# A change to a kernel

A Trainium2 kernel in Tile. Each change is traced through the code before it is run; then its result is given, and at the end why.

## The inputs

The reference program's inputs, by name, type and shape:

~~~text
x: float32 [32, 64, 1024]
itok_B_0_15: int32 [32]
itok_B_3_7: int32 [32]
L0_cond_weights: float32 [16, 64, 64]
L0_ffn_weight: float32 [1024, 1024]
L0_ffn_lora_A: float32 [8, 1024, 16]
L0_ffn_lora_B: float32 [8, 16, 1024]
L0_ffn_gw1: float32 [32, 1024]
L0_ffn_gb1: float32 [32]
L0_ffn_ln_gamma: float32 [32]
L0_ffn_ln_beta: float32 [32]
L0_ffn_gw2: float32 [8, 32]
L0_ffn_gb2: float32 [8]
L1_cond_weight: float32 [8, 1024, 1024]
L1_ffn_w_gate: float32 [2752, 1024]
L1_ffn_w_up: float32 [2752, 1024]
L1_ffn_w_down: float32 [1024, 2752]
~~~

## The kernel

This version passes the check below. Parts that the changes do not touch are left out, as marked.

~~~python
from contextlib import ExitStack
import numpy as np
import concourse.bass as bass
import concourse.tile as tile
from concourse import mybir
from concourse.bass import ds
from concourse._compat import with_exitstack
F32 = mybir.dt.float32
F16 = mybir.dt.float16
F8 = mybir.dt.float8e4
I32 = mybir.dt.int32
AF = mybir.ActivationFunctionType
ALU = mybir.AluOpType
AX = mybir.AxisListType
PSUM = bass.MemoryType.PSUM
DRAM = bass.MemoryType.DRAM
B, S, D = 32, 64, 1024
N = B * S
P = 128
KB = D // P
TB = 512
NTB = N // TB
NE, R = 8, 16
GH = 4 * NE
CAP = float(int(3.0 * N / NE))
NL = 8
SLOTS = 17
E0, EN = 3, 5
I = 2752
NBLK = I // P
NJ = NBLK // 2
EPS = 1e-5
XS = 64.0
WS = 1024.0
DS = 1.0 / WS
PS_ = 1.0 / (XS * WS)
TWS = 8.0
LBS = XS * WS / TWS / R
# ... lines 39 to 58 left out
):
    nc = tc.nc
    V, A, G, T, SY = nc.vector, nc.scalar, nc.gpsimd, nc.tensor, nc.sync
    const = ctx.enter_context(tc.tile_pool(name="const", bufs=1))
    big = ctx.enter_context(tc.tile_pool(name="big", bufs=8))
    stp = ctx.enter_context(tc.tile_pool(name="stp", bufs=4))
    dram = ctx.enter_context(tc.tile_pool(name="dram", bufs=1, space=DRAM))
    x1d = dram.tile([KB // 2, NTB, P, 2, TB], F32, name="x1d")
    y1d = [dram.tile([SLOTS * P + N, w], F16, name=f"y1d{i}") for i, w in enumerate((1024, 512, 512))]
    y1e = dram.tile([SLOTS * P + TB, 512], F16, name="y1e")
    qgd = [dram.tile([P, 7 * 512], F8, name=f"qgd{i}") for i in range(NBLK)]
    qdd = [dram.tile([P, NJ * P], F8, name=f"qdd{i}") for i in range(28)]
    qpd = [dram.tile([P, 4 * P], F8, name=f"qpd{i}") for i in range(4)]
    pos_i = const.tile([1, B], I32, name="pos_i")
    sle_i = const.tile([1, 2, SLOTS], I32, name="sle_i")
    wru_i = const.tile([1, B], I32, name="wru_i")
    pru_i = const.tile([1, B], I32, name="pru_i")
    rare_i = const.tile([1, 1], I32, name="rare_i")
    ones32 = const.tile([P, P], F32, name="ones32")
    V.memset(ones32, 1.0)
    NACC = 44
    acc = const.tile([P, 3, NACC], F32, name="acc")
    V.memset(acc, 0.0)
    thr = const.tile([P, 8], F32, name="thr")
    wmp = ExitStack()
    lwp = wmp.enter_context(tc.tile_pool(name="lwp", bufs=1, side="right"))
    lbs = lwp.tile([P, 2, D], F16, name="lbs")
    tws = lwp.tile([P, 2, N], F16, name="tws")
    def split(hi, lo, src, scale, hi_eng=None, lo_eng=None):
        A.activation(hi, src, AF.Copy, scale=scale)
        (lo_eng or V).scalar_tensor_tensor(lo, src, scale, hi, ALU.mult, ALU.subtract)
    pvals = {}
    def pos_val(eng, b):
        if (eng, b) not in pvals:
            src, top = (pru_i, SLOTS * P + b * S) if eng is SY else (pos_i, min(b * P + S, SLOTS * P - S))
            pvals[(eng, b)] = eng.value_load(src[0:1, b : b + 1], min_val=0, max_val=top)
        return pvals[(eng, b)]
    y0 = {}
    psB = ctx.enter_context(tc.tile_pool(name="psB", bufs=8, space=PSUM))
    l0 = ExitStack()
    l0c = l0.enter_context(tc.tile_pool(name="l0c", bufs=1))
    l0s = l0.enter_context(tc.tile_pool(name="l0s", bufs=3))
    l0g = l0.enter_context(tc.tile_pool(name="l0g", bufs=1))
    agf = l0c.tile([P, KB, 160], F32, name="agf")
    c64 = l0c.tile([P, 1], F32, name="c64")
    V.memset(c64, XS)
    crow = l0c.tile([1, B], I32, name="crow")
    tabf = stp.tile([P, 16, S], F32, tag="st", name="tabf")
    tab = l0c.tile([P, 16, 2, S], F16, name="tab")
    tabw = tab.rearrange("p e h d -> p (e h d)")
    blk = l0c.tile([P, B // 2, 2, P], F16, name="blk")
    V.memset(blk, 0.0)
    ags = l0c.tile([P, KB, 2, 160], F16, name="ags")
    eyes = l0c.tile([P, P], F32, name="eyes")
    gv = l0c.tile([P, 3 * GH + NE * GH + NE], F32, name="gv")
    tmp = l0c.tile([P, N // P, 160], F32, name="tmp")
    NT = N // P
    gb1 = gv[:, 0:GH]
    gam = gv[:, GH : 2 * GH]
    bet = gv[:, 2 * GH : 3 * GH]
    gw2 = gv[:, 3 * GH : 3 * GH + NE * GH].rearrange("p (e j) -> p e j", j=GH)
    gb2 = gv[:, 3 * GH + NE * GH :]
    oh1 = l0g.tile([P, NT, NE], F32, name="oh1")
    oh2 = l0g.tile([P, NT, NE], F32, name="oh2")
    p1 = l0g.tile([P, NT], F32, name="p1")
    p2 = l0g.tile([P, NT], F32, name="p2")
    desc = l0g.tile([P, NE], F32, name="desc")
    for e in range(NE):
        G.memset(desc[:, e : e + 1], float(NE - e))
    epst = l0g.tile([P, 1], F32, name="epst")
    G.memset(epst, EPS)
    def router(t0, nt):
        sh = [P, nt, GH]
        s3 = [P, nt, NE]
        def g(shape, nm):
            return l0s.tile(shape, F32, tag=f"r_{nm}", name=f"{nm}_{t0}", bufs=1)
        bc = lambda v, n: v.unsqueeze(2).to_broadcast([P, nt, n])
        bm = lambda v, n: v.unsqueeze(1).to_broadcast([P, nt, n])
        h = g(sh, "h")
        V.tensor_tensor(h, tmp[:, t0 : t0 + nt, 128:160], bm(gb1, GH), ALU.add)
        mu = g([P, nt], "mu")
        V.tensor_reduce(mu, h, AX.X, ALU.add)
        V.tensor_scalar(mu, mu, 1.0 / GH, None, ALU.mult)
        V.tensor_tensor(h, h, bc(mu, GH), ALU.subtract)
        sq = g(sh, "sq")
        V.tensor_tensor(sq, h, h, ALU.mult)
        var = g([P, nt], "var")
        V.tensor_reduce(var, sq, AX.X, ALU.add)
        yield
        A.activation(var, var, AF.Sqrt, bias=epst, scale=1.0 / GH)
        V.reciprocal(var, var)
        V.tensor_tensor(h, h, bc(var, GH), ALU.mult)
        V.tensor_tensor(h, h, bm(gam, GH), ALU.mult)
        V.tensor_tensor(h, h, bm(bet, GH), ALU.add)
        V.tensor_scalar(h, h, 0.0, None, ALU.max)
        yield
        pr = g([P, nt, NE, GH], "pr")
        V.tensor_tensor(
            pr,
            h.unsqueeze(2).to_broadcast([P, nt, NE, GH]),
            gw2.unsqueeze(1).to_broadcast([P, nt, NE, GH]),
            ALU.mult,
        )
        ga = g(s3, "ga")
        V.tensor_reduce(ga, pr, AX.X, ALU.add)
        V.tensor_tensor(ga, ga, bm(gb2, NE), ALU.add)
        yield
        key = g(s3, "key")
        def top(src, o):
            v = g([P, nt], "v" + o.name[:3])
            V.tensor_reduce(v, src, AX.X, ALU.max)
            V.tensor_tensor(key, src, bc(v, NE), ALU.is_ge)
            V.tensor_tensor(key, key, bm(desc, NE), ALU.mult)
            kv = g([P, nt], "kv")
            V.tensor_reduce(kv, key, AX.X, ALU.max)
            V.tensor_tensor(o[:, t0 : t0 + nt, :], key, bc(kv, NE), ALU.is_equal)
            return v
        v1 = top(ga, oh1)
        g2 = g(s3, "g2")
        V.scalar_tensor_tensor(g2, oh1[:, t0 : t0 + nt, :], -3.0e38, ga, ALU.mult, ALU.add)
        v2 = top(g2, oh2)
        V.tensor_tensor(p2[:, t0 : t0 + nt], v2, v1, ALU.subtract)
    def down(q):
        tb = q // 4
        y = y0[tb]
        cols = slice((q % 4) * P, (q % 4) * P + P)
        pg = psB.tile([P, 2, 160], F32, tag="ps", name=f"pg{q}")
        for k in range(KB):
            T.matmul(pg, y[0][:, k, cols], ags[:, k, :, :], start=(k == 0), stop=False)
            T.matmul(pg[:, 0, :], y[1][:, k, cols], ags[:, k, 0, :], start=False, stop=(k == KB - 1))
        t2 = l0s.tile([P, 160], F32, tag="t2", name=f"t2_{q}")
        A.activation(t2, pg[:, 1, :], AF.Copy, scale=PS_)
        V.scalar_tensor_tensor(tmp[:, q, :], pg[:, 0, :], PS_, t2, ALU.mult, ALU.add)
    def slot_table():
        def t(nm, n=B, dt=F32):
            return l0g.tile([B, n], dt, name=f"s_{nm}")
        def total(v, n, nm):
            ps = psB.tile([P, n], F32, tag="ps", name=f"sp_{nm}")
            T.matmul(ps[0:B], ones32[0:B, 0:B], v, start=True, stop=True)
            return ps[0:B]
        idr_i, idc_i, idcs = t("idr_i", dt=I32), t("idc_i", 1, I32), t("idcs", idc.shape[1])
        SY.dma_start(idr_i, ids.to_broadcast([B, B]))
        SY.dma_start(idc_i, ids.rearrange("o b -> b o"))
        SY.dma_start(idcs, idc)
        low, lowt = idcs[:, 0:B], idcs[:, B : 2 * B]
        bat, sl = idcs[0:1, 2 * B : 3 * B], idcs[:, 3 * B :]
        yield
        idr, idk = t("idr"), t("idk", 1)
        V.tensor_copy(idr, idr_i)
        V.tensor_copy(idk, idc_i)
        eq, m1, m2 = t("eq"), t("m1"), t("m2")
        V.tensor_scalar(eq, idr, idk, None, ALU.is_equal)
        V.tensor_tensor(m1, eq, low, ALU.mult)
        rkp = total(m1, B, "rk")
        rkc = t("rkc", 1)
        V.tensor_tensor(m2, eq, lowt, ALU.mult)
        V.tensor_reduce(rkc, m2, AX.X, ALU.add)
        yield
        rk = t("rk", B + 1)
        V.tensor_copy(rk[:, 0:B], rkp)
        V.tensor_copy(rk[:, B : B + 1], rkc)
        hi_, half, ev = t("hi_", B + 1, I32), t("half", B + 1), t("ev", B + 1)
        V.tensor_copy(hi_, rk)
        V.tensor_scalar(hi_, hi_, 1, None, ALU.bitwise_and)
        V.tensor_copy(half, hi_)
        V.tensor_scalar(ev, half, -1.0, 1.0, ALU.mult, ALU.add)
        evc = ev[:, B : B + 1]
        V.tensor_scalar(m1, low, evc, None, ALU.mult)
        sep = total(m1, B, "se")
        sec = t("sec", 1)
        V.tensor_tensor(m2, lowt, ev[:, 0:B], ALU.mult)
        V.tensor_reduce(sec, m2, AX.X, ALU.add)
        yield
        m3, m4 = t("m3"), t("m4", SLOTS)
        V.tensor_scalar(m3, rk[:, 0:B], -1.0, rkc, ALU.add, ALU.is_equal)
        V.scalar_tensor_tensor(m3, m3, sec, eq, ALU.mult, ALU.mult)
        sop = total(m3, B, "so")
        V.tensor_tensor(idk, idk, evc, ALU.mult)
        V.tensor_scalar(m4, sl, sec, idk, ALU.is_equal, ALU.mult)
        sfp = total(m4, SLOTS, "sf")
        yield
        r = slice(0, 1)
        pf, so, rare, mx, sf = (t(nm, n)[r] for nm, n in (("pf", B), ("so", B), ("rare", 1), ("mx", 1), ("sf", SLOTS)))
        V.tensor_tensor(so, sop[r], half[r, 0:B], ALU.mult)
        V.tensor_tensor(pf, sep[r], ev[r, 0:B], ALU.mult)
        V.tensor_tensor(pf, pf, so, ALU.add)
        V.scalar_tensor_tensor(pf, pf, 2.0, half[r, 0:B], ALU.mult, ALU.add)
        V.tensor_scalar(pf, pf, float(S), float(SLOTS * P - S), ALU.mult, ALU.min)
        V.tensor_copy(pos_i, pf)
        V.tensor_reduce(rare, ev[r, 0:B], AX.X, ALU.add)
        V.tensor_scalar(rare, rare, float(SLOTS), None, ALU.is_gt)
        V.tensor_scalar(so, idr[r], float(E0), None, ALU.is_lt)
        V.tensor_reduce(mx, so, AX.X, ALU.max)
        V.tensor_tensor(rare, rare, mx, ALU.max)
        V.tensor_copy(rare_i, rare)
        V.tensor_tensor(so, bat, pf, ALU.subtract)
        V.scalar_tensor_tensor(pf, so, rare, pf, ALU.mult, ALU.add)
        V.tensor_copy(pru_i, pf)
        V.tensor_scalar(wru_i, idr[r], 256.0, None, ALU.mult)
        V.tensor_scalar(sf, sfp[r], 256.0, -256.0 * E0, ALU.mult, ALU.add)
        V.tensor_scalar(sle_i[:, 0, :], sf, 0.0, None, ALU.max)
        V.tensor_scalar(sle_i[:, 1, :], sf, 0.0, 256.0 * EN, ALU.max, ALU.add)
    def abs_step(i):
        if i < 2 * NBLK:
            s_ = stp.tile([P, 4, 256], F32, tag="st", name=f"ab{i}")
            SY.dma_start(s_, gu[i // 2, :, (i % 2) * 4 : (i % 2) * 4 + 4])
            for m in range(2):
                v = s_[:, :, m * P : m * P + P]
                A.activation(v, v, AF.Abs, accum_out=acc[:, m, i : i + 1])
        elif i == 2 * NBLK:
            s_ = stp.tile([P, KB, P], F32, tag="st", name=f"ab{i}")
            SY.dma_start(s_, gut)
            for m in range(2):
                v = s_[:, :, m * 64 : m * 64 + 64]
                A.activation(v, v, AF.Abs, accum_out=acc[:, m, i : i + 1])
        elif i < 2 * NBLK + 25:
            op, h = divmod(i - 2 * NBLK - 1, 6)
            s_ = stp.tile([P, 8, P], F32, tag="st", name=f"ab{i}")
            if h < 5:
                SY.dma_start(s_, wq[op, :, h * 8 : h * 8 + 8, :])
                A.activation(s_, s_, AF.Abs, accum_out=acc[:, 2, op * 5 + h : op * 5 + h + 1])
            else:
                SY.dma_start(s_[:, 0:4, :], wq[op, :, 40:44, :])
                v = s_[:, 0:4:2, :]
                A.activation(v, v, AF.Abs, accum_out=acc[:, 2, 20 + op : 21 + op])
                v = s_[0:64, 1:4:2, :]
                A.activation(v, v, AF.Abs, accum_out=acc[0:64, 2, 24 + op : 25 + op])
    def tw_block(tb):
        pt = psB.tile([P, 4, P], F32, tag="ps", name=f"pt{tb}")
        for t in range(4):
            T.transpose(pt[:, t, :], tmp[:, tb * 4 + t, 0:128], eyes)
        sl_ = slice(tb * TB, tb * TB + TB)
        pf_ = pt.rearrange("p a b -> p (a b)")
        split(tws[:, 0, sl_], tws[:, 1, sl_], pf_, 1.0)
    wpool = wmp.enter_context(tc.tile_pool(name="wpool", bufs=2, side="right"))
    xtp = wmp.enter_context(tc.tile_pool(name="xtp", bufs=2, side="right"))
    wm = {}
    def load_wm(op):
        wm[op] = wpool.tile([P, 2, KB, 256], F16, tag="wm", name=f"wm{op}")
        for k in (0, 4):
            wf = stp.tile([P, 4, 256], F32, tag="st", name=f"wf{op}_{k}")
            SY.dma_start(wf, wmain[op, :, k : k + 4])
            yield
            split(wm[op][:, 0, k : k + 4], wm[op][:, 1, k : k + 4], wf, WS)
            yield
    def main_steps(op, o, tb):
        ps = psB.tile([P, TB], F32, tag="ps", name=f"ps{op}_{o}_{tb}")
        oc = slice(o * P, o * P + P)
        first = True
        for wh, yh in ((0, 0), (1, 0), (0, 1)):
            for k in range(KB):
                T.matmul(ps, wm[op][:, wh, k, oc], y0[tb][yh][:, k, :], start=first, stop=False)
                first = False
                yield ps
    def main_mm(op, o, tb):
        for ps in main_steps(op, o, tb):
            pass
        return ps
    def lora_mm(ps, op, o, tb):
        oc = slice(op * 256 + o * P, op * 256 + o * P + P)
        tk = slice(tb * TB, tb * TB + TB)
        for i, (wh, yh) in enumerate(((0, 0), (1, 0), (0, 1))):
            T.matmul(ps, lbs[:, wh, oc], tws[:, yh, tk], start=False, stop=(i == 2))
    xtiles = {}
    def finish(ps, op, o, tb):
        if o == 0:
            xtiles[tb] = xtp.tile([P, 2, TB], F32, tag="xt", name=f"xt{op}_{tb}")
            SY.dma_start(xtiles[tb], xt[op, tb])
        xx = xtiles[tb]
        V.scalar_tensor_tensor(xx[:, o, :], ps, PS_, xx[:, o, :], ALU.mult, ALU.add)
        if o == 1:
            G.dma_start(x1d[op, tb], xx)
            hl = xtp.tile([P, 2, 2, TB], F16, tag="hl", name=f"hl{op}_{tb}")
            split(hl[:, 0], hl[:, 1], xx, XS)
            eng = V
            for j in range(TB // S):
                pv = pos_val(eng, tb * (TB // S) + j)
                eng.tensor_copy(xsl[op][:, :, :, ds(pv, S)], hl[:, :, :, j * S : j * S + S])
    bb = nc.cur_bb.bb.instructions
    seen = [len(bb)]
    last_of = {}
    def strict():
        for ins in bb[seen[0] :]:
            e = ins.engine
            if e in (T.engine, V.engine, A.engine, G.engine, SY.engine):
                if e in last_of:
                    tc.add_manual_dep(
                        ins,
                        last_of[e],
                        mybir.DependencyInfo(mybir.DependencyClass.NoSync, mybir.DependencyReason.DATA),
                        reason="strict",
                    )
                last_of[e] = ins.name
        seen[0] = len(bb)
    NQ = B // 2
    xf, xh = {}, {}
    POOL_LO = (6, 8, 10, 12, 14)
    def fetch(q):
        if q < NQ:
            xf[q] = l0s.tile([P, D], F32, tag="xf", name=f"xf{q}", bufs=4)
            SY.dma_start(xf[q], x[q])
    def split_x(q):
        if q >= NQ:
            return
        h = xh[q] = l0s.tile([P, 2, D], F16, tag="xh", name=f"xh{q}")
        A.activation(h[:, 0, :], xf[q], AF.Copy, scale=XS)
        if q in POOL_LO:
            G.tensor_tensor(xf[q], xf[q], c64.to_broadcast([P, D]), ALU.mult)
            G.tensor_tensor(h[:, 1, :], xf[q], h[:, 0, :], ALU.subtract)
        else:
            V.scalar_tensor_tensor(h[:, 1, :], xf[q], XS, h[:, 0, :], ALU.mult, ALU.subtract)
    def mix(q):
        tb = q // 4
        if q % 4 == 0:
            y0[tb] = [big.tile([P, KB, TB], F16, tag="big", name=f"y0_{tb}_{i}") for i in range(2)]
        y, h = y0[tb], xh[q]
        cols = slice((q % 4) * P, (q % 4) * P + P)
        for g in range(2):
            pc = psB.tile([P, 4, P], F32, tag="ps", name=f"pc{q}_{g}")
            for t in range(4):
                tt = slice((g * 4 + t) * P, (g * 4 + t) * P + P)
                T.matmul(pc[:, t, :], h[:, 0, tt], blk[:, q, 0, :], start=True, stop=False)
                T.matmul(pc[:, t, :], h[:, 0, tt], blk[:, q, 1, :], start=False, stop=False)
                T.matmul(pc[:, t, :], h[:, 1, tt], blk[:, q, 0, :], start=False, stop=True)
            split(y[0][:, g * 4 : g * 4 + 4, cols], y[1][:, g * 4 : g * 4 + 4, cols], pc, DS)
    order = [(op, o, tb) for op in range(2) for tb in range(NTB) for o in range(2)]
    order += [
        (op, o, tb) for op, tbs in ((2, (0, 1)), (3, (0, 1)), (3, (2, 3)), (2, (2, 3))) for tb in tbs for o in range(2)
    ]
    LA = 6
    ahead = []
    def ahead_steps():
        for u in order[:LA]:
            for n, ps in enumerate(main_steps(*u)):
                if n == 0:
                    ahead.append((ps, u))
                yield
    fill = ahead_steps()
    def run(gen, n=1):
        for _ in range(n):
            next(gen, None)
    SY.dma_start(tabf, w0)
    SY.dma_start(crow, cond)
    fetch(0)
    fetch(1)
    V.tensor_scalar(crow, crow, 7, None, ALU.logical_shift_left)
    split(tab[:, :, 0, :], tab[:, :, 1, :], tabf, WS)
    for q in range(NQ):
        for h in range(2):
            b = 2 * q + h
            cv = G.value_load(crow[0:1, b : b + 1], min_val=0, max_val=15 * P)
            pr = slice(h * S, h * S + S)
            G.tensor_copy(
                blk[pr, q, :, h * S : h * S + S], tabw[pr, ds(cv, P)].rearrange("p (h d) -> p h d", h=2)
            )
    SY.dma_start(agf, ag)
    fetch(2)
    split_x(0)
    split_x(1)
    SY.dma_start(gv, gvec.to_broadcast([P, gv.shape[1]]))
    wm0, table = load_wm(0), slot_table()
    ai, routers = 0, []
    for q in range(NQ):
        fetch(q + 3)
        if q == 1:
            SY.dma_start(eyes, eye)
            run(wm0)
        if q == 2:
            run(table)
        split_x(q + 2)
        mix(q)
        if q == 0:
            split(ags[:, :, 0, :], ags[:, :, 1, :], agf, WS)
        else:
            down(q - 1)
        if q and q % 4 == 0:
            routers.append(router(q - 4, 4))
        if routers:
            run(routers[-1])
        if q in (2, 3, 4):
            run(wm0)
        if q >= 4:
            run(table)
        if q >= 6:
            run(fill, 6)
        if q == 9:
            lbf = stp.tile([P, D], F32, tag="st", name="lbf")
            SY.dma_start(lbf, lb)
        if q == 11:
            split(lbs[:, 0, :], lbs[:, 1, :], lbf, LBS)
    down(NQ - 1)
    for _ in router(NQ - 4, 4):
        pass
    run(fill, 40)
    A.activation(p2, p2, AF.Exp)
    V.tensor_scalar(p1, p2, 1.0, None, ALU.add)
    V.reciprocal(p1, p1)
    V.tensor_tensor(p2, p2, p1, ALU.mult)
    cn = l0g.tile([P, 2, NE], F32, name="cn")
    V.tensor_reduce(cn[:, 0, :], oh1.rearrange("p t e -> p e t"), AX.X, ALU.add)
    V.tensor_reduce(cn[:, 1, :], oh2.rearrange("p t e -> p e t"), AX.X, ALU.add)
    cp = psB.tile([P, 2 * NE], F32, tag="ps", name="cp")
    T.matmul(cp, ones32, cn.rearrange("p k e -> p (k e)"), start=True, stop=True)
    run(fill, 12)
    al = l0g.tile([P, 2, NE], F32, name="al")
    V.tensor_scalar(al.rearrange("p k e -> p (k e)"), cp, CAP, TWS, ALU.is_le, ALU.mult)
    b3 = lambda v: v.unsqueeze(1).to_broadcast([P, NT, NE])
    c3 = lambda v: v.unsqueeze(2).to_broadcast([P, NT, NE])
    for o, p_, k in ((oh1, p1, 0), (oh2, p2, 1)):
        V.tensor_tensor(o, o, c3(p_), ALU.mult)
        V.tensor_tensor(o, o, b3(al[:, k, :]), ALU.mult)
    V.tensor_tensor(oh1, oh1, oh2, ALU.add)
    for tb in range(NTB):
        tv = tmp[:, tb * 4 : tb * 4 + 4, 0:128].rearrange("p t (e r) -> p t e r", r=R)
        V.tensor_tensor(
            tv, tv, oh1[:, tb * 4 : tb * 4 + 4, :].unsqueeze(3).to_broadcast([P, 4, NE, R]), ALU.mult
        )
    for tb in range(NTB):
        tw_block(tb)
        if tb == 0:
            run(fill, LA * 24)
    strict()
    def scales():
        sm = const.tile([P, 3], F32, name="sm")
        V.tensor_reduce(sm, acc, AX.X, ALU.add)
        tp = psB.tile([P, 3], F32, tag="ps", name="tp")
        T.matmul(tp, ones32, sm, start=True, stop=True)
        V.tensor_scalar(thr[:, 5:8], tp, 1.0 / (I * D), None, ALU.mult)
        tv = const.tile([P, 3], F32, name="tv")
        V.tensor_scalar(tv, thr[:, 5:8], EPS, 0.5, ALU.add, ALU.mult)
        V.tensor_copy(thr3[:, 0:3], tv)
        V.tensor_scalar(thr3[:, 3:6], tv, -1.0, None, ALU.mult)
        V.tensor_tensor(gsc, thr[:, 5:6], thr[:, 6:7], ALU.mult)
        V.tensor_scalar(gsc, gsc, 1.0 / XS, None, ALU.mult)
        V.tensor_scalar(fsc, thr[:, 7:8], -1.0 / XS, None, ALU.mult)
    thr3 = const.tile([P, 6], F32, name="thr3")
    gsc = const.tile([P, 1], F32, name="gsc")
    fsc = const.tile([P, 1], F32, name="fsc")
    wk = {}
    def load_w1(c, k):
        pool, tag = (
            (wkx, "wkx") if (c, k) in ((0, 6), (0, 7), (2, 0), (2, 1))
            else (big2 if (c, k) in ((1, 0), (1, 1), (2, 2), (2, 3)) else big, "big")
        )
        t = pool.tile([P, 2, EN, 256], F16, tag=tag, name=f"wk{c}_{k}")
        wk[(c, k)] = t
        for e, n in ((0, 3), (3, EN - 3)):
            s_ = stp.tile([P, n, 256], F32, tag="st", name=f"w1s{c}_{k}_{e}")
            SY.dma_start(s_, w1[c, k, :, E0 + e : E0 + e + n])
            split(t[:, 0, e : e + n], t[:, 1, e : e + n], s_, WS)
    l0.close()
    xslp = ExitStack()
    xpool = xslp.enter_context(tc.tile_pool(name="xslp", bufs=1))
    wkx = xslp.enter_context(tc.tile_pool(name="wkx", bufs=2))
    xsl = []
    for op in range(4):
        t = xpool.tile([P, 2, 2, SLOTS * P], F16, name=f"xsl{op}")
        G.memset(t.rearrange("p a b c -> p (a b c)").bitcast(F32), 0.0)
        xsl.append(t)
    for ps, u in ahead:
        lora_mm(ps, *u)
        finish(ps, *u)
    run(load_wm(1), 4)
    es = []
    for n_, u in enumerate(order[LA:]):
        op, o, tb = u
        if (op, o) == (1, 0) and tb in (0, 3):
            run(load_wm(2 + tb // 3), 4)
        ps = main_mm(*u)
        lora_mm(ps, *u)
        finish(ps, *u)
        if n_ == 0:
            rare_v = nc.values_load(rare_i[0:1, 0:1], min_val=0, max_val=1)
        for _ in range(4):
            abs_step(ai)
            ai += 1
        if n_ < SLOTS:
            es.append([
                T.value_load(sle_i[0:1, h, n_ : n_ + 1], min_val=h * EN * 256, max_val=(h * EN + EN - 1) * 256)
                for h in range(2)
            ])
    KS = (0, 1, 2, 3, 6, 7, 4, 5)
    for k in KS:
        load_w1(0, k)
    wmp.close()
    YD = ((y1d[0], 0), (y1d[0], 512), (y1d[1], 0), (y1d[2], 0))
    big2 = ctx.enter_context(tc.tile_pool(name="big2", bufs=2, side="right"))
    qsp = ctx.enter_context(tc.tile_pool(name="qsp", bufs=4, side="right"))
    ffa = ctx.enter_context(tc.tile_pool(name="ffa", bufs=2, side="right"))
    cd = ExitStack()
    cdp = cd.enter_context(tc.tile_pool(name="cdp", bufs=2, side="right"))
    def quant(dst, src, m, tag, shape):
        a = ffa.tile(shape, F8, tag="qa", name=f"qa{tag}")
        ins = V.tensor_scalar(a, src, thr3[:, m : m + 1], None, ALU.is_gt, saturate=False)
        if tag[0] == "d":
            tc.keep_in_program_order(ins)
        V.scalar_tensor_tensor(dst, src, thr3[:, 3 + m : 4 + m], a, ALU.is_lt, ALU.subtract, saturate=False)
    A11, A12, A22, S1, S2, S3, S4 = range(7)
    def left_sums(q, a21, only=None):
        sums = (
            (S1, a21, q[A22], ALU.add),
            (S2, q[S1], q[A11], ALU.subtract),
            (S3, q[A11], a21, ALU.subtract),
            (S4, q[A12], q[S2], ALU.subtract),
        )
        for d, a, b, op in sums if only is None else sums[only : only + 1]:
            a, b = (q[v] if isinstance(v, int) else v for v in (a, b))
            ins = G.tensor_tensor(q[d], a, b, op, saturate=False)
            if only is not None:
                tc.keep_in_program_order(ins)
    qg, qx, sp_last = {}, {}, [None]
    def quant_gu(i, h):
        if i not in qg:
            qg[i] = qsp.tile([P, 7, 512], F8, tag="qs", name=f"qg{i}")
            qx[i] = ffa.tile([P, 512], F8, tag="qx", name=f"qx{i}")
        q, a21 = qg[i], qx[i]
        s_ = stp.tile([P, 4, 256], F32, tag="st", name=f"gs{i}_{h}")
        sp_last[0] = SY.dma_start(s_, gu[i, :, h * 4 : h * 4 + 4])
        for m, d in ((0, q[:, A11 + h]), (1, q[:, A22] if h else a21)):
            quant(d.rearrange("p (k o) -> p k o", o=P), s_[:, :, m * P : m * P + P], m, f"g{i}_{h}_{m}", [P, 4, P])
        if h == 1:
            left_sums([q[:, j] for j in range(7)], a21)
            G.dma_start(qgd[i], q.rearrange("p a b -> p (a b)"))
    qtail = const.tile([P, KB, P], F8, name="qtail")
    def quant_tail(h):
        s_ = stp.tile([P, 4, P], F32, tag="st", name=f"gst{h}")
        SY.dma_start(s_, gut[:, h * 4 : h * 4 + 4])
        for m in range(2):
            c_ = slice(m * 64, m * 64 + 64)
            quant(qtail[:, h * 4 : h * 4 + 4, c_], s_[:, :, c_], m, f"gt{h}{m}", [P, 4, 64])
    yt = {}
    def load_y1(tb, part, js):
        k0, k1, src = ((0, 8, y1d[0]), None, (0, 4, y1d[1]), (4, 8, y1d[2] if tb else y1e))[part]
        key = (tb, part // 2)
        if key not in yt:
            yt[key] = (big if tb % 2 else big2).tile([P, KB, TB], F16, tag="big", name=f"yt{tb}_{part // 2}")
        for j in js:
            rv = pos_val(SY, tb * (TB // S) + j)
            SY.dma_start_transpose(yt[key][:, k0:k1, j * S : j * S + S], src[ds(rv, S), :])
    tt = {}
    def combos(tb, c):
        HT = TB // 2
        if c == 0:
            for c_ in range(2):
                tt[(tb, c_)] = big.tile([P, 2, 2, 4, HT], F16, tag="big", name=f"tt{tb}_{c_}")
        for k in range(2):
            z = big.tile([P, 8, HT], F32, tag="big", name=f"zy{tb}_{c}_{k}")
            for r in range(2):
# ... lines 607 to 610 left out
                )
            V.tensor_tensor(z[:, 4:6], z[:, 1:4:2], z[:, 0:3:2], ALU.subtract)
            (V if tb == 0 else G).tensor_tensor(
                z[:, 6:8], z[:, 3:4].to_broadcast([P, 2, HT]), z[:, 1:5:3], ALU.subtract
            )
            V.tensor_tensor(z[:, 5], z[:, 4], z[:, 5], ALU.subtract)
            t = tt[(tb, c)]
            A.activation(t[:, k, 0], z[:, 4:8], AF.Copy)
            V.tensor_tensor(t[:, k, 1], z[:, 4:8], t[:, k, 0], ALU.subtract)
    def rare_ids():
        pks = [psB.tile([S, 256], F32, tag="ps", name=f"pr{c}") for c in range(4)]
        with tc.If(rare_v > 0):
            with tc.tile_pool(name="rp", bufs=2, side="right") as rp:
                for b in range(B):
                    wv = SY.value_load(wru_i[0:1, b : b + 1], min_val=0, max_val=(NL - 1) * 256)
                    t0 = b % (TB // S) * S
                    for k in range(KB):
                        xr_ = rp.tile([P, S], F32, tag="rx", name=f"rx{b}_{k}")
                        SY.dma_start(xr_, x1d[k // 2, b // (TB // S), :, k % 2, t0 : t0 + S])
                        xs = rp.tile([P, 2, S], F16, tag="rh", name=f"rh{b}_{k}")
                        split(xs[:, 0], xs[:, 1], xr_, XS)
                        s_ = stp.tile([P, 4, 256], F32, tag="st", name=f"rs{b}_{k}")
                        SY.dma_start(s_, w1[:, k].rearrange("c p e o -> p c (e o)")[:, :, ds(wv, 256)])
                        wr = cdp.tile([P, 2, 4, 256], F16, tag="yo", name=f"wr{b}_{k}")
                        split(wr[:, 0], wr[:, 1], s_, WS)
                        for c in range(4):
                            for i, (xi, wi) in enumerate(((0, 0), (0, 1), (1, 0))):
                                T.matmul(
                                    pks[c], xs[:, xi, :], wr[:, wi, c], start=(k == 0 and i == 0), stop=(k == KB - 1 and i == 2)
                                )
                    for c in range(4):
                        yo = rp.tile([S, 2, 256], F16, tag="ro", name=f"ro{c}_{b}")
                        split(yo[:, 0, :], yo[:, 1, :], pks[c], DS)
                        yd, c0 = YD[c]
                        r0 = SLOTS * P + b * S
                        for yd_, c_ in ((yd, c0),) + (((y1e, 0),) if c == 3 and b < TB // S else ()):
                            G.dma_start(yd_[r0 : r0 + S, c_ : c_ + 512], yo.rearrange("p h o -> p (h o)"))
    NC = 4
    NPRE = tuple(range(NBLK))
    pre = [lambda h=h: quant_tail(h) for h in range(2)] + [lambda i=i, h=h: quant_gu(i, h) for i in NPRE for h in range(2)]
    share = {0: (0, 4, 4, 4, 0), 1: (3, 3, 3, 3, 0), 2: (3, 3, 3, 3, 0), 3: (3, 3, 3, 3, 0)}
    for c in range(NC):
# ... lines 653 to 656 left out
        for gi, (g0, gn) in enumerate(((0, 4), (4, 4), (8, 3), (11, 3), (14, 3))):
# ... lines 658 to 660 left out
            pss = [psB.tile([P, 256], F32, tag="ps", name=f"pk{c}_{g0 + j}") for j in range(gn)]
# ... lines 662 to 678 left out
            yo = cdp.tile([P, 4, 2, 256], F16, tag="yo", name=f"yo{c}_{g0}")
# ... lines 680 to 699 left out
    HT = TB // 2
    inp = ctx.enter_context(tc.tile_pool(name="inp", bufs=8))
    plp = ctx.enter_context(tc.tile_pool(name="plp", bufs=2))
    qdp = ctx.enter_context(tc.tile_pool(name="qdp", bufs=12))
    xrp = ctx.enter_context(tc.tile_pool(name="xrp", bufs=2))
    ORDER = (1, 2, 5, 6, 7, 3, 4)
    PROD = {
        1: (A11, "B11"), 6: (S2, "T2"), 2: (A12, "B21"), 5: (S1, "T1"), 7: (S3, "T3"), 3: (S4, "B22"), 4: (A22, "T4"),
    }
    TI = {"T1": 0, "T4": 1, "T3": 2, "T2": 3}
    QI = {"B11": 0, "B21": 1, "B22": 2, "T1": 3, "T4": 4, "T3": 5, "T2": 6}
    qd, qpl = {}, {}
    for tb in range(NTB):
        def bsrc(which, kb, hl):
            c, k = kb // 2, kb % 2
            if which[0] == "T":
                return tt[(tb, c)][:, k, hl, TI[which], :]
            r, n = int(which[1]) - 1, int(which[2]) - 1
            return yt[(tb, r)][:, c * 4 + hl * 2 + k, n * HT : n * HT + HT]
        def new_ps(nm):
            return psB.tile([P, 2, HT], F32, tag="ps", name=f"{nm}_{tb}")
        def get_q(i):
            if tb == 0 and i not in NPRE:
                for h in range(2):
                    quant_gu(i, h)
            else:
                qg[i] = qsp.tile([P, 7, 512], F8, tag="qs", name=f"qh{tb}_{i}")
                sp_last[0] = SY.dma_start(qg[i].rearrange("p a b -> p (a b)"), qgd[i])
        def quant_d(op, prev):
            q = [None] * 7
            nm = lambda j: f"qd{op}_{j}"
            qpl[op] = plp.tile([P, 4, P], F8, tag="qpl", name=f"qpl_{op}", bufs=3)
            a21 = qdp.tile([P, NJ, P], F8, tag="qd", name=nm("x"))
            for j in (A11, A12, A22, S1, S2, S3, S4):
                q[j] = qdp.tile([P, NJ, P], F8, tag="qd", name=nm(j))
            qd[op] = q
            for n, d in ((0, q[A11]), (1, q[A12]), (3, q[A22]), (2, a21)):
                for h in range(2):
                    s_ = stp.tile([P, 5, P], F32, tag="st", name=f"ds{op}_{n}_{h}")
# ... lines 739 to 741 left out
            s_ = stp.tile([P, 4, P], F32, tag="st", name=f"ds{op}_p")
# ... lines 743 to 752 left out
        def put_d(op):
            tc.keep_in_program_order(SY.dma_start(qpd[op], qpl[op].rearrange("p a b -> p (a b)")))
            for j in (A11, A12, A22, S1, S2, S3, S4):
                tc.keep_in_program_order(SY.dma_start(qdd[op * 7 + j], qd[op][j].rearrange("p a b -> p (a b)")))
        def load_d(op):
            nm = lambda j: f"qe{tb}_{op}_{j}"
            qpl[op] = plp.tile([P, 4, P], F8, tag="qpl", name=f"qpe{tb}_{op}", bufs=3)
            SY.dma_start(qpl[op].rearrange("p a b -> p (a b)"), qpd[op])
            qd[op] = [None] * 7
            for j in (A11, A12, A22, S1, S2, S3, S4):
                qd[op][j] = qdp.tile([P, NJ, P], F8, tag="qd", name=nm(j))
                SY.dma_start(qd[op][j].rearrange("p a b -> p (a b)"), qdd[op * 7 + j])
        def quant_down():
            for op, prev in ((1, None), (2, 1), (3, 2), (0, 3)):
                yield from quant_d(op, prev)
            put_d(0)
# ... lines 769 to 776 left out
        for gi, g in enumerate(groups):
# ... lines 778 to 785 left out
            z = big.tile([P, 8, HT], F32, tag="big", name=f"z{tb}_{gi}")
# ... lines 787 to 822 left out
            if nb == 2:
                qt = (big if gi >= 8 else inp).tile(
# ... lines 825 to 827 left out
                def finish_pair(z=z, qt=qt, za=za, zb=zb):
                    V.tensor_tensor(z[:, 4:6], zb, za, ALU.subtract)
                    (V if tb == 0 else G).tensor_tensor(z[:, 6:8], z[:, 3:4].to_broadcast([P, 2, HT]), z[:, 0:5:4], ALU.subtract)
                    V.tensor_tensor(z[:, 5], z[:, 4], z[:, 5], ALU.subtract)
                    tc.keep_in_program_order(A.activation(qt[:, 0], z[:, 1:8], AF.Copy, scale=gsc))
                    tc.keep_in_program_order(
                        V.scalar_tensor_tensor(qt[:, 1], z[:, 1:8], gsc, qt[:, 0], ALU.mult, ALU.subtract)
                    )
                pend.append(finish_pair)
            else:
                last = plp.tile([P, 2, 2, HT], F16, tag="last", name=f"last{tb}")
                A.activation(last[:, 0], z[:, 0:2], AF.Copy, scale=gsc)
                V.scalar_tensor_tensor(last[:, 1], z[:, 0:2], gsc, last[:, 0], ALU.mult, ALU.subtract)
        tail = plp.tile([P, TB], F16, tag="tail", name=f"tail{tb}")
        pt = psB.tile([P, TB], F32, tag="ps", name=f"pt{tb}")
# ... lines 843 to 848 left out
        gt_ = xrp.tile([P, TB], F32, tag="gt", name=f"gt{tb}", bufs=1)
# ... lines 850 to 855 left out
        for op in range(4):
            if op + 1 < 4:
                load_d(op + 1)
            xr = xrp.tile([P, 2, 2, HT], F32, tag="xr", name=f"xr{tb}_{op}")
            SY.dma_start(xr.rearrange("p r n t -> p r (n t)"), x1d[op, tb])
            z = big.tile([P, 8, HT], F32, tag="big", name=f"zd{tb}_{op}")
            def plain(dst, r, n, start):
                cols = slice(n * HT, n * HT + HT)
                for i, (w_, m_) in enumerate(((2 * r, last[:, 0, n]), (2 * r, last[:, 1, n]), (2 * r + 1, tail[:, cols]))):
                    T.matmul(dst, qpl[op][:, w_, :], m_, start=(start and i == 0), stop=(i == 2))
            def put(dst, pk):
                V.scalar_tensor_tensor(dst, pk, fsc, dst, ALU.mult, ALU.add)
# ... lines 868 to 902 left out
            if tb + 1 < NTB:
                if op in (1, 2):
                    combos(tb + 1, op - 1)
                if op == 3:
                    for i in groups[0]:
                        qg[i] = qsp.tile([P, 7, 512], F8, tag="qs", name=f"qh{tb + 1}_{i}")
                        SY.dma_start(qg[i].rearrange("p a b -> p (a b)"), qgd[i])
def kernel(**inputs):
# ... lines 911 to 960 left out
    args = [
        nc.dram_tensor(k, v.shape, mybir.dt.from_np(v.dtype), kind="ExternalInput").ap() for k, v in arrs.items()
    ]
    oap = nc.dram_tensor("out_0", (KB // 2, NTB, P, 2, TB), F32, kind="ExternalOutput").ap()
# ... lines 965 to 970 left out
~~~

## The check

Each version is built for the chip and then run in the instruction-level simulator with its race detector on. The run must end, and the outputs must be finite and agree with the reference within bounds. A version can fail by a data race, a semaphore race, a deadlock, NaN or inf, wrong values, a read of memory that it has not written, or a refusal by the build. The simulator fills memory that was never written with NaN and refuses most reads of bytes that still belong to an earlier tile. Tile gives a tile its slot at its first write; tiles of one tag take their slots in the order in which the code first writes them, while other ready work may be reordered; a deadlock over slots is found when the kernel is built.

## Change 1, to the kernel above

~~~diff
--- before.py
+++ after.py
@@ -136,48 +136,65 @@
         bm = lambda v, n: v.unsqueeze(1).to_broadcast([P, nt, n])
         h = g(sh, "h")
         V.tensor_tensor(h, tmp[:, t0 : t0 + nt, 128:160], bm(gb1, GH), ALU.add)
+        yield
         mu = g([P, nt], "mu")
         V.tensor_reduce(mu, h, AX.X, ALU.add)
-        V.tensor_scalar(mu, mu, 1.0 / GH, None, ALU.mult)
-        V.tensor_tensor(h, h, bc(mu, GH), ALU.subtract)
+        yield
+        V.scalar_tensor_tensor(h, bc(mu, GH), -1.0 / GH, h, ALU.mult, ALU.add)
+        yield
         sq = g(sh, "sq")
         V.tensor_tensor(sq, h, h, ALU.mult)
+        yield
         var = g([P, nt], "var")
         V.tensor_reduce(var, sq, AX.X, ALU.add)
         yield
         A.activation(var, var, AF.Sqrt, bias=epst, scale=1.0 / GH)
+        yield
         V.reciprocal(var, var)
+        yield
         V.tensor_tensor(h, h, bc(var, GH), ALU.mult)
+        yield
         V.tensor_tensor(h, h, bm(gam, GH), ALU.mult)
+        yield
         V.tensor_tensor(h, h, bm(bet, GH), ALU.add)
+        yield
+        pr = g([P, nt, NE, GH], "pr")
         V.tensor_scalar(h, h, 0.0, None, ALU.max)
         yield
-        pr = g([P, nt, NE, GH], "pr")
         V.tensor_tensor(
             pr,
             h.unsqueeze(2).to_broadcast([P, nt, NE, GH]),
             gw2.unsqueeze(1).to_broadcast([P, nt, NE, GH]),
             ALU.mult,
         )
+        yield
         ga = g(s3, "ga")
         V.tensor_reduce(ga, pr, AX.X, ALU.add)
+        yield
         V.tensor_tensor(ga, ga, bm(gb2, NE), ALU.add)
         yield
         key = g(s3, "key")
         def top(src, o):
             v = g([P, nt], "v" + o.name[:3])
             V.tensor_reduce(v, src, AX.X, ALU.max)
+            yield
             V.tensor_tensor(key, src, bc(v, NE), ALU.is_ge)
+            yield
             V.tensor_tensor(key, key, bm(desc, NE), ALU.mult)
+            yield
             kv = g([P, nt], "kv")
             V.tensor_reduce(kv, key, AX.X, ALU.max)
+            yield
             V.tensor_tensor(o[:, t0 : t0 + nt, :], key, bc(kv, NE), ALU.is_equal)
+            yield
             return v
-        v1 = top(ga, oh1)
+        v1 = yield from top(ga, oh1)
         g2 = g(s3, "g2")
         V.scalar_tensor_tensor(g2, oh1[:, t0 : t0 + nt, :], -3.0e38, ga, ALU.mult, ALU.add)
-        v2 = top(g2, oh2)
+        yield
+        v2 = yield from top(g2, oh2)
         V.tensor_tensor(p2[:, t0 : t0 + nt], v2, v1, ALU.subtract)
+        yield
     def down(q):
         tb = q // 4
         y = y0[tb]
@@ -192,10 +209,6 @@
     def slot_table():
         def t(nm, n=B, dt=F32):
             return l0g.tile([B, n], dt, name=f"s_{nm}")
-        def total(v, n, nm):
-            ps = psB.tile([P, n], F32, tag="ps", name=f"sp_{nm}")
-            T.matmul(ps[0:B], ones32[0:B, 0:B], v, start=True, stop=True)
-            return ps[0:B]
         idr_i, idc_i, idcs = t("idr_i", dt=I32), t("idc_i", 1, I32), t("idcs", idc.shape[1])
         SY.dma_start(idr_i, ids.to_broadcast([B, B]))
         SY.dma_start(idc_i, ids.rearrange("o b -> b o"))
@@ -205,59 +218,102 @@
         yield
         idr, idk = t("idr"), t("idk", 1)
         V.tensor_copy(idr, idr_i)
+        yield
         V.tensor_copy(idk, idc_i)
+        yield
         eq, m1, m2 = t("eq"), t("m1"), t("m2")
         V.tensor_scalar(eq, idr, idk, None, ALU.is_equal)
+        yield
         V.tensor_tensor(m1, eq, low, ALU.mult)
-        rkp = total(m1, B, "rk")
+        yield
         rkc = t("rkc", 1)
         V.tensor_tensor(m2, eq, lowt, ALU.mult)
+        yield
         V.tensor_reduce(rkc, m2, AX.X, ALU.add)
+        yield
+        for _ in range(4):
+            yield
+        rkp = psB.tile([P, B], F32, tag="ps", name="rkp")[0:B]
+        T.matmul(rkp, ones32[0:B, 0:B], m1, start=True, stop=True)
         yield
         rk = t("rk", B + 1)
         V.tensor_copy(rk[:, 0:B], rkp)
+        yield
         V.tensor_copy(rk[:, B : B + 1], rkc)
+        yield
         hi_, half, ev = t("hi_", B + 1, I32), t("half", B + 1), t("ev", B + 1)
         V.tensor_copy(hi_, rk)
+        yield
         V.tensor_scalar(hi_, hi_, 1, None, ALU.bitwise_and)
+        yield
         V.tensor_copy(half, hi_)
+        yield
         V.tensor_scalar(ev, half, -1.0, 1.0, ALU.mult, ALU.add)
+        yield
         evc = ev[:, B : B + 1]
         V.tensor_scalar(m1, low, evc, None, ALU.mult)
-        sep = total(m1, B, "se")
+        yield
         sec = t("sec", 1)
         V.tensor_tensor(m2, lowt, ev[:, 0:B], ALU.mult)
+        yield
         V.tensor_reduce(sec, m2, AX.X, ALU.add)
         yield
         m3, m4 = t("m3"), t("m4", SLOTS)
         V.tensor_scalar(m3, rk[:, 0:B], -1.0, rkc, ALU.add, ALU.is_equal)
+        yield
         V.scalar_tensor_tensor(m3, m3, sec, eq, ALU.mult, ALU.mult)
-        sop = total(m3, B, "so")
+        yield
         V.tensor_tensor(idk, idk, evc, ALU.mult)
+        yield
         V.tensor_scalar(m4, sl, sec, idk, ALU.is_equal, ALU.mult)
-        sfp = total(m4, SLOTS, "sf")
-        yield
+        yield
+        for _ in range(4):
+            yield
+        sp = psB.tile([P, 2 * B + SLOTS], F32, tag="ps", name="sp")
+        sep, sop, sfp = sp[0:B, 0:B], sp[0:B, B : 2 * B], sp[0:B, 2 * B :]
+        for d, v in ((sep, m1), (sop, m3), (sfp, m4)):
+            T.matmul(d, ones32[0:B, 0:B], v, start=True, stop=True)
+            yield
         r = slice(0, 1)
         pf, so, rare, mx, sf = (t(nm, n)[r] for nm, n in (("pf", B), ("so", B), ("rare", 1), ("mx", 1), ("sf", SLOTS)))
         V.tensor_tensor(so, sop[r], half[r, 0:B], ALU.mult)
+        yield
         V.tensor_tensor(pf, sep[r], ev[r, 0:B], ALU.mult)
+        yield
         V.tensor_tensor(pf, pf, so, ALU.add)
+        yield
         V.scalar_tensor_tensor(pf, pf, 2.0, half[r, 0:B], ALU.mult, ALU.add)
+        yield
         V.tensor_scalar(pf, pf, float(S), float(SLOTS * P - S), ALU.mult, ALU.min)
+        yield
         V.tensor_copy(pos_i, pf)
+        yield
         V.tensor_reduce(rare, ev[r, 0:B], AX.X, ALU.add)
+        yield
         V.tensor_scalar(rare, rare, float(SLOTS), None, ALU.is_gt)
+        yield
         V.tensor_scalar(so, idr[r], float(E0), None, ALU.is_lt)
+        yield
         V.tensor_reduce(mx, so, AX.X, ALU.max)
+        yield
         V.tensor_tensor(rare, rare, mx, ALU.max)
+        yield
         V.tensor_copy(rare_i, rare)
+        yield
         V.tensor_tensor(so, bat, pf, ALU.subtract)
+        yield
         V.scalar_tensor_tensor(pf, so, rare, pf, ALU.mult, ALU.add)
+        yield
         V.tensor_copy(pru_i, pf)
+        yield
         V.tensor_scalar(wru_i, idr[r], 256.0, None, ALU.mult)
+        yield
         V.tensor_scalar(sf, sfp[r], 256.0, -256.0 * E0, ALU.mult, ALU.add)
+        yield
         V.tensor_scalar(sle_i[:, 0, :], sf, 0.0, None, ALU.max)
+        yield
         V.tensor_scalar(sle_i[:, 1, :], sf, 0.0, 256.0 * EN, ALU.max, ALU.add)
+        yield
     def abs_step(i):
         if i < 2 * NBLK:
             s_ = stp.tile([P, 4, 256], F32, tag="st", name=f"ab{i}")
@@ -350,13 +406,26 @@
                     )
                 last_of[e] = ins.name
         seen[0] = len(bb)
+    def behind():
+        for ins in bb[seen[0] :]:
+            if ins.engine in last_of and ins.engine != SY.engine:
+                tc.add_manual_dep(
+                    ins,
+                    last_of[ins.engine],
+                    mybir.DependencyInfo(mybir.DependencyClass.NoSync, mybir.DependencyReason.DATA),
+                    reason="behind",
+                )
     NQ = B // 2
-    xf, xh = {}, {}
-    POOL_LO = (6, 8, 10, 12, 14)
+    xf, xh, routers, tables = {}, {}, [], []
+    POOL_LO = (8, 10, 12, 14)
     def fetch(q):
         if q < NQ:
             xf[q] = l0s.tile([P, D], F32, tag="xf", name=f"xf{q}", bufs=4)
             SY.dma_start(xf[q], x[q])
+    def slack():
+        for gen in (routers, tables, routers):
+            if gen:
+                run(gen[0])
     def split_x(q):
         if q >= NQ:
             return
@@ -381,6 +450,7 @@
                 T.matmul(pc[:, t, :], h[:, 0, tt], blk[:, q, 1, :], start=False, stop=False)
                 T.matmul(pc[:, t, :], h[:, 1, tt], blk[:, q, 0, :], start=False, stop=True)
             split(y[0][:, g * 4 : g * 4 + 4, cols], y[1][:, g * 4 : g * 4 + 4, cols], pc, DS)
+            slack()
     order = [(op, o, tb) for op in range(2) for tb in range(NTB) for o in range(2)]
     order += [
         (op, o, tb) for op, tbs in ((2, (0, 1)), (3, (0, 1)), (3, (2, 3)), (2, (2, 3))) for tb in tbs for o in range(2)
@@ -397,6 +467,7 @@
     def run(gen, n=1):
         for _ in range(n):
             next(gen, None)
+    A.activation(p1[:, 0:1], epst, AF.Sqrt)
     SY.dma_start(tabf, w0)
     SY.dma_start(crow, cond)
     fetch(0)
@@ -415,51 +486,64 @@
     fetch(2)
     split_x(0)
     split_x(1)
+    split(ags[:, :, 0, :], ags[:, :, 1, :], agf, WS)
     SY.dma_start(gv, gvec.to_broadcast([P, gv.shape[1]]))
-    wm0, table = load_wm(0), slot_table()
-    ai, routers = 0, []
+    wm0 = load_wm(0)
+    ai = 0
     for q in range(NQ):
         fetch(q + 3)
         if q == 1:
             SY.dma_start(eyes, eye)
             run(wm0)
-        if q == 2:
-            run(table)
+            tables.append(slot_table())
+            run(tables[0])
+        if q in (5, 9, 13):
+            for r_ in routers:
+                run(r_, 99)
+            routers[:] = [router(q - 5, 4)]
         split_x(q + 2)
+        slack()
         mix(q)
-        if q == 0:
-            split(ags[:, :, 0, :], ags[:, :, 1, :], agf, WS)
-        else:
+        if q >= 6:
+            run(fill, 6)
+        if q:
             down(q - 1)
-        if q and q % 4 == 0:
-            routers.append(router(q - 4, 4))
-        if routers:
-            run(routers[-1])
+            slack()
         if q in (2, 3, 4):
             run(wm0)
-        if q >= 4:
-            run(table)
         if q >= 6:
-            run(fill, 6)
+            abs_step(ai)
+            ai += 1
         if q == 9:
             lbf = stp.tile([P, D], F32, tag="st", name="lbf")
             SY.dma_start(lbf, lb)
         if q == 11:
             split(lbs[:, 0, :], lbs[:, 1, :], lbf, LBS)
+    run(tables[0], 99)
+    run(fill, 9)
     down(NQ - 1)
-    for _ in router(NQ - 4, 4):
-        pass
-    run(fill, 40)
-    A.activation(p2, p2, AF.Exp)
-    V.tensor_scalar(p1, p2, 1.0, None, ALU.add)
-    V.reciprocal(p1, p1)
-    V.tensor_tensor(p2, p2, p1, ALU.mult)
+    run(routers[0], 99)
+    lastr = router(NQ - 4, 4)
+    run(lastr, 8)
+    A.activation(p1[:, 0:1], epst, AF.Exp)
+    run(lastr, 99)
+    for _ in range(6):
+        abs_step(ai)
+        ai += 1
+    run(fill, 58)
     cn = l0g.tile([P, 2, NE], F32, name="cn")
     V.tensor_reduce(cn[:, 0, :], oh1.rearrange("p t e -> p e t"), AX.X, ALU.add)
     V.tensor_reduce(cn[:, 1, :], oh2.rearrange("p t e -> p e t"), AX.X, ALU.add)
     cp = psB.tile([P, 2 * NE], F32, tag="ps", name="cp")
     T.matmul(cp, ones32, cn.rearrange("p k e -> p (k e)"), start=True, stop=True)
-    run(fill, 12)
+    A.activation(p2, p2, AF.Exp)
+    V.tensor_scalar(p1, p2, 1.0, None, ALU.add)
+    V.reciprocal(p1, p1)
+    V.tensor_tensor(p2, p2, p1, ALU.mult)
+    for _ in range(4):
+        abs_step(ai)
+        ai += 1
+    run(fill, 10)
     al = l0g.tile([P, 2, NE], F32, name="al")
     V.tensor_scalar(al.rearrange("p k e -> p (k e)"), cp, CAP, TWS, ALU.is_le, ALU.mult)
     b3 = lambda v: v.unsqueeze(1).to_broadcast([P, NT, NE])
@@ -477,6 +561,8 @@
         tw_block(tb)
         if tb == 0:
             run(fill, LA * 24)
+    wm1 = load_wm(1)
+    run(wm1, 4)
     strict()
     def scales():
         sm = const.tile([P, 3], F32, name="sm")
@@ -518,7 +604,6 @@
     for ps, u in ahead:
         lora_mm(ps, *u)
         finish(ps, *u)
-    run(load_wm(1), 4)
     es = []
     for n_, u in enumerate(order[LA:]):
         op, o, tb = u
@@ -540,6 +625,7 @@
     KS = (0, 1, 2, 3, 6, 7, 4, 5)
     for k in KS:
         load_w1(0, k)
+    behind()
     wmp.close()
     YD = ((y1d[0], 0), (y1d[0], 512), (y1d[1], 0), (y1d[2], 0))
     big2 = ctx.enter_context(tc.tile_pool(name="big2", bufs=2, side="right"))
~~~

### Trace

1. Hunks in diff order.
 - Router: a `yield` after nearly every instruction; the mean's scale and subtract merge into one `V.scalar_tensor_tensor`; `top` becomes a generator. Tags `r_*`, bufs=1.
 - Slot table: `total` goes; PSUM tiles `rkp` and one shared `sp` [P, 81], tag "ps"; more yields.
 - New `behind()`; `routers`, `tables` and `slack()`; `POOL_LO` loses 6.
 - `mix` calls `slack` per group.
 - A dummy Sqrt writes `p1[:, 0:1]`.
 - The `ags` split moves ahead of the loop; routers start at q = 5, 9, 13; `fill` precedes `down`; `abs_step` enters the loop.
 - Epilogue: explicit exhausting of generators, ten more `abs_step` calls, a dummy Exp, the real Exp moved behind `cp`.
 - `load_wm(1)` moves before `strict()`; `behind()` runs before `wmp.close()`.

2. Router arithmetic. The new line gives (mu_sum * -1/GH) + h, which is h minus the mean, as the two removed lines gave. Nothing else in the router reads `mu`. In0 is a step-0 SBUF broadcast and in1 is `h`, both legal for VectorE. The `pr = g(...)` move writes nothing.

3. Does a router read `tmp` before `down` wrote it? `router(q - 5, 4)` at q=5 reads blocks 0 to 3, and `down(q - 1)` at q=4 traced block 3. At q=9 blocks 4 to 7 are traced (block 7 at q=8); at q=13 blocks 8 to 11. The last, `router(12, 4)`, follows `down(15)`. All four hold.

4. Can two routers overlap on bufs=1 tags? A router has 14 yields up to `ga`, 5 in `top`, 1, 5, and 1: 26. Before each new one, `run(r_, 99)` exhausts the old; `run(routers[0], 99)` precedes `lastr`, which gets 8 then 99. `key` and `kv` are shared by the two `top` calls of one router only, in sequence; the second `kv` is first written after the first's `is_equal` read. So slots free in program order.

5. Python names. `slack` uses `run`, defined further down, but it is first called inside the q loop, after the definition. `tables` is empty at q=0 and `if gen` skips it; it is filled at q=1, so `tables[0]` after the loop exists. `yield from top(...)` returns `v`, so `v1` and `v2` are tiles. `ai = 0` remains.

6. The slot table's held operands. Before, `total(m1, B, "se")` ran at once; now its matmul comes after `m3`, `m4`. Is `m1` overwritten meanwhile? After `V.tensor_scalar(m1, low, evc, ...)` the writes go to `sec`, `m2`, `m3`, `idk`, `m4`. `m1` survives. The earlier `rkp` matmul reads the older `m1`, and it is traced before the overwrite, so Tile's tracking orders that WAR.

7. Three groups in one bank. `sp` is 81 fp32, 324 bytes, inside 2 KiB; columns 0:32, 32:64, 64:81. Each group is a single matmul with start=True, stop=True. The Trainium skill's PSUM page says a `first_mm` matmul clears the bits over the bank and quadrant, not the data. No group adds a second matmul, so the cleared bits of a neighbour are never consulted. Columns 0:32 keep their sums.
 Could VectorE read `sop` while the `sfp` matmul writes? Reads are traced after all three, and Tile serializes same-bank pairs of two engines within a tensor. Each VectorE instruction takes only one PSUM input (`sop[r]` with SBUF `half`, `sep[r]` with `ev`, `sfp[r]` alone).

8. PSUM slots, 8 of tag "ps", under program order because `strict()` chains each engine. `fill` gives 6 steps for q = 6..15: 60, then 9: 69. A unit has 24 steps, so units 0, 1, 2 are open: 3 banks. `sp` holds one until the table ends by `run(tables[0], 99)`. With pc or pg in rotation, at most 6 or so are needed. Then 58 steps make 127: the sixth unit opens at step 121, so 6 banks held, `sp` already released. `cp` is the seventh; 10 more steps give 137, opening nothing; `al` reads `cp`. Then `pt0` to `pt3` rotate through the two left. No slot waits for a later release.

9. Does `fill` read unready data? Unit 0 needs `wm[0]` complete: `run(wm0)` at q = 1, 2, 3, 4 does DMA, split, DMA, split. Step 49 begins tb=1 at q=14, with `y0[1]` finished at q=7. Step 97 needs `y0[2]`, finished at q=11. Good.

10. `stp`, 4 slots of "st". `abs_step` DMAs a tile and ScalarE reads it straight away, so it is released in program order. `lbf` is held from q=9 to q=11 while the `ab` tiles of q=9 and 10 use the other three. Indices: 10 in the loop, 6, 4 give `ai` = 20 before the main loop; then 26 units of 4 reach 124, past the 67 real steps; higher `i` matches no branch. Every step runs once, and columns stay below 44.

11. Dummy activations. `epst` is memset earlier on GpSimd; `p1[:, 0:1]` is written by ScalarE and later wholly written by `V.tensor_scalar(p1, p2, ...)`, a tracked WAW. `p2` is complete in 16 columns before Exp because `lastr` is exhausted; its users come after. `cn` reads `oh1`, `oh2` before they are scaled, as needed. `ags`: the `agf` DMA is traced before the moved split, and `down` after it.

12. `load_wm(1)` before `strict()`. Four `next` calls run both DMAs and both splits. `wm` has two slots, `wm0` in one, so no wait; the pool is already open. The `st` tiles come free in order. The first six units are all op 0, so nothing needs `wm1` sooner.

13. `behind()`. Does it form a cycle? Each post-`strict` instruction on TensorE, VectorE, ScalarE or GpSimd gets an edge to `last_of` of its own engine, always earlier in the program. It does not chain later instructions to each other, so matmuls on `wm1` may still pass the `wm3` splits that wait for that slot. A deadlock would need a strict-segment instruction waiting on a later release; steps 8, 10 and 12 find none. The SY loads stay free. How `nc.values_load` expands is not shown; its edge also points backwards.

14. `POOL_LO` without 6 sends that block through `V.scalar_tensor_tensor`, the same value. SBUF gains no tile. The omitted parts of `combos` and `quant_d` are untouched, and so is `rare_ids`.

15. Weighing. No place yields a fault. The riskiest new access is the shared `sp` bank, closed by each group being one start/stop matmul on disjoint columns; second is `behind()`, closed by edges only to `last_of`, which precedes them. The remaining doubt is a slot or builder interaction with the added edges. The forecast is a pass.

Verdict before the run: it passes the check (chance of passing: 85 in 100).

### Result

The version passed the check.

## Why change 1 passed

A near version read memory that it had not written, or went out of bounds:

~~~text
RuntimeError: Attempt to read data for sbuf tensor tmp_162 (id: 25) accessed memory that's partially uninitialized
~~~

From that version to this one (the hunks that bear on the fault; 7 others are left out):

~~~diff
--- before.py
+++ after.py
@@ -490,11 +498,13 @@
             tables.append(slot_table())
             run(tables[0])
-        if q in (4, 8, 12):
+        if q in (5, 9, 13):
             for r_ in routers:
                 run(r_, 99)
-            routers[:] = [router(q - 4, 4)]
+            routers[:] = [router(q - 5, 4)]
         split_x(q + 2)
         slack()
         mix(q)
+        if q >= 6:
+            run(fill, 6)
         if q:
             down(q - 1)
~~~

The tightest place is where a router starts. Its first instruction reads four blocks, `tmp[:, t0 : t0 + nt, 128:160]`, and only `down(q)` writes those columns of block q of `tmp`. In the loop `down(q - 1)` comes after `split_x`, `slack()` and `mix(q)`, and `slack()` already advances the router.

The near version began `router(q - 4, 4)` at `q in (4, 8, 12)`. At q = 4, the `slack()` before `mix(q)` traced the read of blocks 0 to 3. `down(3)` came later in that same trip, so blocks 0 to 2 were written and block 3 was not. That matches "partially uninitialized" on `tmp_162`. The message names the tensor, not the reader; the router's first add is the likely one.

This version uses `q in (5, 9, 13)` with `router(q - 5, 4)`. At q = 5, block 3 was traced at q = 4; at q = 9, block 7 at q = 8; at q = 13, block 11 at q = 12. The last router follows `down(NQ - 1)`. In the kernel before the change, `routers.append(router(q - 4, 4))` stood after `down(q - 1)`, and that order protected it.

The deciding rule comes from the stated check: a version can fail by a read of memory that it has not written. Tile's tracked dependencies cannot order a read behind a write that the code issues later.

On a chip. No chip run of this version is shown, and a pass in the simulator leaves that open.

The trace in hindsight. The forecast was right. Step 3 decided it: it checked each router start against the `down` calls before it. Step 15 ranked the shared `sp` bank and `behind()` as riskiest, while the near run shows the router start was.

Step 10, "the `ab` tiles of q=9 and 10": q = 9's `abs_step` precedes the `lbf` DMA, and q = 11's precedes the `lbs` split, so the tiles first written during the hold are those of q = 10 and 11.

Step 13, "Each post-`strict` instruction": only those issued before the `behind()` call get an edge.

Step 13 left the expansion of `nc.values_load` open. The pass settles that the added edges build and run without deadlock in the simulator.

To carry over. When a generator's steps are moved earlier in a loop trip, list the blocks its first read covers and check that each block's writer is issued before that trip's first advance, not merely later in the same trip.
